# A change to a kernel

A Trainium2 kernel in raw Bass. Each change is traced through the code before it is run; then its result is given, and at the end why.

## The inputs

From the reference program:

~~~python
kernel_name = 'mk_decoder_preln_d1_seqx_r8_259a26'
~~~

The reference program's inputs, by name, type and shape:

~~~text
x: float32 [32, 64, 256]
ctx_2048: float32 [32, 64, 256]
L0_attn_Wq: float32 [256, 256]
L0_attn_Wk: float32 [256, 256]
L0_attn_Wv: float32 [256, 256]
L0_attn_Wo: float32 [256, 256]
L0_xattn_Wq: float32 [256, 256]
L0_xattn_bq: float32 [256]
L0_xattn_Wkv: float32 [256, 512]
L0_xattn_bkv: float32 [512]
L0_xattn_Wp: float32 [256, 256]
L0_xattn_bp: float32 [256]
L0_ffn_gate: float32 [8, 256]
L0_ffn_expert_bias: float32 [8]
L0_ffn_w1: float32 [8, 128, 256]
L0_ffn_w2: float32 [8, 256, 128]
L0_ffn_w3: float32 [8, 128, 256]
L0_ffn_shared_w1: float32 [128, 256]
L0_ffn_shared_w2: float32 [256, 128]
L0_ffn_shared_w3: float32 [128, 256]
~~~

## The kernel

This version passes the check below. Parts that the changes do not touch are left out, as marked.

~~~python
from contextlib import ExitStack
import numpy as np
import concourse.bass as bass
from concourse import mybir
F32 = mybir.dt.float32
BF16 = mybir.dt.bfloat16
F16 = mybir.dt.float16
U8 = mybir.dt.uint8
U16 = mybir.dt.uint16
ALU = mybir.AluOpType
ACT = mybir.ActivationFunctionType
AX = mybir.AxisListType
P = 128
D = 256
C = D // P
H = 16
HD = D // H
# ... lines 18 to 21 left out
NTOK = 32 * 64
T = NTOK // P
SEQ = 64
KEYS = 512
HALF = NTOK // 2
RING = 4
# ... lines 28 to 37 left out
    def starts(self):
        return isinstance(self.idx, int) and self.idx == 0
    def exists(self):
        return not isinstance(self.idx, int) or 0 <= self.idx < T
    def starts(self):
        return isinstance(self.idx, int) and self.idx == 0
    def exists(self):
        return not isinstance(self.idx, int) or 0 <= self.idx < T
# ... lines 46 to 62 left out
def layer_kernel(nc, a):
    with ExitStack() as ctx:
        def sb(name, shape, dt=F32):
            return ctx.enter_context(nc.sbuf_tensor(name, shape, dt))
        def sem(name):
            return ctx.enter_context(nc.semaphore(name))
        ident = sb("ident", [P, P])
        ident_bf = sb("ident_bf", [P, P], BF16)
        ident_f16 = sb("ident_f16", [P, P], F16)
# ... lines 72 to 75 left out
        earlier = sb("earlier", [P, E, E])
        neg1024 = sb("neg1024", [P, P], F16)
# ... lines 78 to 84 left out
        w_p = sb("w_p", [P, C, D])
        b_p = sb("b_p", [P, D])
        w_gate = sb("w_gate", [P, C, E])
        b_expert = sb("b_expert", [P, E])
        w_s1 = sb("w_s1", [P, C, F])
        w_s3 = sb("w_s3", [P, C, F])
        w_s2 = sb("w_s2", [F, D])
        w_1 = sb("w_1", [P, E, C, F], BF16)
        w_3 = sb("w_3", [P, E, C, F], BF16)
        w_2 = sb("w_2", [F, E, D], BF16)
        v_max = sb("v_max", [P, C])
        v_scale = sb("v_scale", [P, C])
        v_inv = sb("v_inv", [P, C])
        k_max = sb("k_max", [P, 2 * H])
        k_scale = sb("k_scale", [P, 2 * H])
        k_inv = sb("k_inv", [P, 2 * H])
        k_int = sb("k_int", [P, 2 * H, HD])
        keys = sb("keys", [P, H // 2, NTOK], BF16)
        values = sb("values", [P, T, D], F16)
        values4 = sb("values4", [P, T // 4, D], F16)
        score = sb("score", [P, RING, NTOK])
        low = sb("low", [P, RING, 2])
        exp_bias = sb("exp_bias", [P, RING])
        prob = sb("prob", [P, RING, NTOK], F16)
        prob_t = sb("prob_t", [P, RING, T, P], F16)
# ... lines 110 to 116 stand in the diff
                         for i in range(2))
        prob_sum = sb("prob_sum", [P, 2, H])
        queries = sb("queries", [P, 2, H // 2, P], BF16)
        q_neg = sb("q_neg", [P, 2, H])
        x_in = sb("x_in", [P, 2, D])
        x_one = sb("x_one", [P, 2, D])
        x_two = sb("x_two", [P, D])
        x_out = sb("x_out", [P, D])
        stats = sb("stats", [P, 3, 6])
        mean_var = sb("mean_var", [P, 3, 2])
        var_eps = sb("var_eps", [P, 3])
        rstd = sb("rstd", [P, 3])
        shift = sb("shift", [P, 3])
        normed = sb("normed", [P, 3, D])
        normed_t = sb("normed_t", [P, 3, C, P])
        qk = sb("qk", [P, 2 * H, HD])
        qk_sin = sb("qk_sin", [P, 2 * H, HD])
        qk_rot = sb("qk_rot", [P, 2 * H, HD])
        v_tok = sb("v_tok", [P, H, HD])
        product = sb("product", [P, 2, G, H, HD])
        folded = sb("folded", [P, 2, G, H, HD // 2])
        hs = sb("hs", [P, H, H])
        hs_max = sb("hs_max", [P, H])
        hs_exp = sb("hs_exp", [P, H, H])
        hs_sum = sb("hs_sum", [P, H])
# ... lines 142 to 149 left out
        q_parts = sb("q_parts", [P, H, 4, HD], BF16)
        sum_inv = sb("sum_inv", [P, H])
        xo = sb("xo", [P, H, HD])
        xo_t = sb("xo_t", [P, C, P])
        gate_exp = sb("gate_exp", [P, E])
        gate = sb("gate", [P, 4, E])
        ahead = sb("ahead", [P, E, E])
        beats = sb("beats", [P, E, E])
        ties = sb("ties", [P, E, E])
        routed_gate = sb("routed_gate", [P, E])
        routed_both = sb("routed_both", [P, 2, E * D], BF16)
        routed = routed_both[:, 0, :].rearrange("p (e d) -> p e d", e=E)
        routed_t = routed_both[:, 1, :].rearrange("p (e c q) -> p e c q", e=E, c=C)
        k_parts = routed_both[:].rearrange("p r (a h b d) -> p r a h b d", a=2, h=H, b=4)
        shared_tanh = sb("shared_tanh", [F, P])
        shared_h = sb("shared_h", [F, P])
        tanh = sb("tanh", [F, EG, P])
        expert_h = sb("expert_h", [F, E, P], BF16)
        ps_score = ctx.enter_context(nc.psum_tensor("ps_score", [P, 2, 2, KEYS], F32))
        ps_pv = ctx.enter_context(nc.psum_tensor("ps_pv", [P, 512], F32))
        bank = {n: ctx.enter_context(nc.psum_tensor(f"ps_{n}", [P, 512], F32)) for n in (5, 6, 7)}
        bank_bf = {n: bank[n][:, :].bitcast(BF16) for n in bank}
        qkv_loaded = sem("qkv_loaded")
        kv_loaded = sem("kv_loaded")
        cond_loaded = [sem(f"cond_loaded{i}") for i in range(T // 4)]
        w_loaded = sem("w_loaded")
# ... lines 176 to 181 stand in the diff
        k_chain = sem("k_chain")
        k_high = sem("k_high")
        k_rested = sem("k_rested")
        k_mid = sem("k_mid")
        k_split = sem("k_split")
        k_turned = sem("k_turned")
        keys_ready = sem("keys_ready")
        vt_product = sem("vt_product")
        vt_kept = sem("vt_kept")
        v_chain = sem("v_chain")
        v_turned = sem("v_turned")
        values_ready = sem("values_ready")
        values_added = sem("values_added")
        score_made = sem("score_made")
        score_kept = sem("score_kept")
        bias_ready = sem("bias_ready")
        prob_ready = sem("prob_ready")
        prob_turned = [sem(f"prob_turned{i}") for i in range(RING)]
        pv_done = sem("pv_done")
        x_loaded = [sem(f"x_loaded{i}") for i in range(2)]
        ln_stat = [sem(f"ln_stat{i}") for i in range(3)]
        ln_scaled = [sem(f"ln_scaled{i}") for i in range(3)]
        ln_done = [sem(f"ln_done{i}") for i in range(3)]
        ln_turned = [sem(f"ln_turned{i}") for i in range(3)]
        ln_kept = [sem(f"ln_kept{i}") for i in range(3)]
        qkv_made = sem("qkv_made")
        qkv_kept = sem("qkv_kept")
# ... lines 209 to 219 left out
        one_done = sem("one_done")
# ... lines 221 to 224 left out
        q_kept = sem("q_kept")
# ... lines 226 to 253 left out
        def _(sp):
            def load_x(t):
                if (due := (t + -1).due(1)) is not None:
                    sp.wait_ge(one_done, due)
# ... lines 258 to 261 left out
            for buf, name in ((ident, "ident"), (w_qkv, "w_qkv"), (rope_cos, "rope_cos"), (rope_sin, "rope_sin")):
                sp.dma_start(buf[:], a[name]).then_inc(qkv_loaded, 16)
# ... lines 264 to 278 left out
                sp.wait_ge(out_done, t.count(1, 1))
                sp.sem_inc(settled, 1)
                sp.dma_start(a["out"][bass.ds(t.idx, 1)].rearrange("o p d -> (o p) d"), x_out[:]
                             ).then_inc(stored, 16)
            def body(t):
                for h in range(H):
                    if h == 9 and (t + 3).exists():
                        load_x(t + 3)
                    if t.exists():
                        sp.wait_ge(prob_ready, t.count(H, h + 1))
                        sp.sem_inc(settled, 1)
                        if (due := t.due(H, h - RING + 1)) is not None:
                            sp.wait_ge(pv_done, due)
                            sp.sem_inc(settled, 1)
                        sp.dma_start_transpose(prob_t[:, h % RING], prob[:, h % RING, :]
                                               ).then_inc(prob_turned[h % RING], 16)
                    if h == 2 and (t + -2).exists():
                        store(t + -2)
            load_x(Tile(2, 2, 0))
            sp.wait_ge(v_turned, T // 4)
            sp.wait_ge(stage_cast, 3)
            over_tiles(sp, body)
            sp.wait_ge(stored, 16 * T)
        @block.gpsimd
        def _(pool):
# ... lines 304 to 314 stand in the diff
                if (due := t.due(1)) is not None:
                    pool.wait_ge(ln_done[kind], due)
                    pool.sem_inc(settled, 1)
                pool.tensor_scalar(var_eps[:, kind:kind + 1], mean_var[:, kind, 1:2], EPS, None, ALU.add
                    ).then_inc(ln_scaled[kind], 1)
                pool.wait_ge(ln_scaled[kind], t.count(3, 1))
                pool.sem_inc(settled, 1)
                pool.tensor_tensor(rstd[:, kind:kind + 1], var_eps[:, kind:kind + 1], minus_half[:],
                                   ALU.pow).then_inc(ln_scaled[kind], 1)
                pool.wait_ge(ln_scaled[kind], t.count(3, 2))
                pool.sem_inc(settled, 1)
                pool.tensor_scalar(shift[:, kind:kind + 1], mean_var[:, kind, 0:1],
                                   rstd[:, kind:kind + 1], -1.0, ALU.mult, ALU.mult
                    ).then_inc(ln_scaled[kind], 1)
            def add_bias(t):
                pool.wait_ge(ln_done[1], t.count(1, 1))
                pool.sem_inc(settled, 1)
                pool.tensor_tensor(x_one[:, t.par, :], x_one[:, t.par, :], b_p[:], ALU.add).then_inc(bias_added, 1)
            def choose(t):
                pool.wait_ge(gate_scored, t.count(2, 2))
                pool.sem_inc(settled, 1)
                if (due := t.due(E)) is not None:
                    pool.wait_ge(routed_done, due)
                    pool.sem_inc(settled, 1)
                sig, biased, rank = gate[:, 1, :], gate[:, 2, :], gate[:, 3, :]
# ... lines 340 to 372 left out
            def rope(t):
                pool.wait_ge(qkv_kept, t.count(2, 1))
# ... lines 375 to 409 left out
            def value_products(j, t):
                if j == 0:
                    pool.wait_ge(hs_exped, t.count(1, 1))
                    pool.sem_inc(settled, 1)
                    pool.wait_ge(qkv_kept, t.count(2, 2))
                    pool.sem_inc(settled, 1)
                pr = hs_exp[:, G * j:G * j + G, :]
                v = v_tok[:].rearrange("p t d -> p d t")
                fold(G + j, t, pr.unsqueeze(2).to_broadcast([P, G, HD, H]),
                     v.unsqueeze(1).to_broadcast([P, G, HD, H]))
            def body(t):
                a, n, m = t + 2, t + 1, t + -1
                for h in range(H):
                    if a.exists() and h == 0 and not t.starts():
                        ln_scale(0, a)
                    if n.exists() and h in (0, 1):
                        value_products(h + 2, n)
                    if a.exists() and h == 3:
                        rope(a)
                    if m.exists() and h == 4:
                        ln_scale(2, m)
                    if a.exists() and 5 <= h < 9:
                        score_products(h - 5, a)
                    if m.exists() and h == 7:
                        choose(m)
                    if n.exists():
                        if h == (7 if t.starts() else 6):
                            ln_scale(1, n)
                        if h == 9:
                            add_bias(n)
                    if a.exists() and h >= 14:
# ... lines 441 to 446 stand in the diff
            for j in range(G):
                value_products(j, first)
                if j == 1:
                    ln_scale(0, second)
            pool.wait_ge(k_split, T // 2)
            pool.memset(prob[:, 2:4], 1024.0).then_inc(prob_set, 1)
            ln_scale(1, first)
            pool.wait_ge(w_loaded, 16 * 11)
            rope(second)
            add_bias(first)
            for j in range(G):
                score_products(j, second)
            ln_scale(0, Tile(2, 2, 0))
            for j in range(2):
                value_products(j, second)
            over_tiles(pool, body)
        @block.scalar
        def _(act):
            act.wait_ge(qkv_loaded, 16 * 4)
            act.copy(ident_bf[:], ident[:]).then_inc(ident_cast, 1)
            act.copy(ident_f16[:], ident[:]).then_inc(ident_cast, 1)
            def keep_keys(t):
                act.wait_ge(k_turned, t + 1)
                act.copy(keys[:, :, P * t:P * t + P], ps_pv[:, :].bitcast(BF16).rearrange("p (a q) -> p a q", a=H // 2)
                         ).then_inc(keys_ready, 1)
            def high_part_of_keys(u):
                r = u % 2
                act.wait_ge(k_chain, 6 * (u + 1))
# ... lines 475 to 481 stand in the diff
                r = u % 2
                act.wait_ge(k_rested, u + 1)
                act.copy(k_parts[:, r, :, :, 1, :].rearrange("p a h d -> p (a h) d"), k_rest[:, r]
                         ).then_inc(k_mid, 1)
            def bias_values(u):
                act.wait_ge(vt_product, u + 1)
                c, q = u // 4, u % 4
                act.activation(v_t[:, c, KEYS * q:KEYS * q + KEYS], ps_score[:, 1, u % 2, :], ACT.Identity,
                               bias=b_v[:, c:c + 1]).then_inc(vt_kept, 1)
            def keys_and_values(u):
                if 2 <= u:
                    keep_keys(2 * (u - 2))
                if u < T // 2:
                    bias_values(u)
                if 2 <= u:
                    keep_keys(2 * (u - 2) + 1)
                if u < T // 2:
                    high_part_of_keys(u)
                if 1 <= u <= T // 2:
                    middle_part_of_keys(u - 1)
            def keep_values(w):
                act.wait_ge(v_turned, w + 1)
                act.copy(values[:, 4 * w:4 * w + 4, :].rearrange("p a d -> p (a d)"),
                         ps_score[:, w // 2, w % 2, :].bitcast(F16)).then_inc(values_ready, 1)
# ... lines 506 to 511 left out
            def ln_keep(kind, t):
                act.wait_ge(ln_turned[kind], t.count(1, 1))
                if (due := t.due((2, 1, 1)[kind])) is not None:
                    act.wait_ge((qkv_made, xq_made, shared_made)[kind], due)
                act.copy(normed_t[:, kind].rearrange("p c q -> p (c q)"), bank[5][:, 0:D]).then_inc(ln_kept[kind], 1)
            def keep_qkv(i, t):
                act.wait_ge(qkv_made, t.count(2, i + 1))
                if i == 0:
                    if (due := t.due(4)) is not None:
                        act.wait_ge(rope_done, due)
                    act.copy(qk[:].rearrange("p h d -> p (h d)"), bank[6][:, :]).then_inc(qkv_kept, 1)
                else:
                    if (due := t.due(8)) is not None:
                        act.wait_ge(multiplied, due)
                    act.copy(v_tok[:].rearrange("p h d -> p (h d)"), bank[7][:, 0:D]).then_inc(qkv_kept, 1)
# ... lines 527 to 538 left out
            def keep_queries(t):
                act.wait_ge(q_turned, t.count(1, 1))
                if (due := (t + -1).due(2 * H)) is not None:
                    act.wait_ge(score_made, due)
                act.copy(queries[:, t.par].rearrange("p a q -> p (a q)"), bank_bf[5]).then_inc(q_kept, 1)
            def exp_head(h, t):
# ... lines 545 to 553 left out
                act.activation(prob[:, s, :].bitcast(U8)[:, 0::2], score[:, s, :], ACT.Exp,
# ... lines 555 to 590 left out
            def body(t):
                a, n, m, o = t + 2, t + 1, t + -1, t + -2
                late = 2 if t.starts() else 0
                for h in range(H):
# ... lines 595 to 598 left out
                    if a.exists():
                        if h == 1:
                            ln_apply(0, x_in[:, a.par, :], a)
                        if h == 2:
                            ln_keep(0, a)
# ... lines 604 to 611 left out
                    if m.exists():
                        if h == 8:
                            ln_apply(2, x_two[:], m)
                        if h == 9:
                            ln_keep(2, m)
                        if h == 10:
                            gate_and_shared(m)
                    if n.exists():
                        if h == 10 + late:
                            ln_apply(1, x_one[:, n.par, :], n)
                        if h == 11 + late:
                            ln_keep(1, n)
                    if m.exists() and h in (11, 12):
                        route(h - 11, m)
                    if n.exists() and h == 13 + late:
                        keep_queries(n)
                    if m.exists() and h in (13, 14):
                        keep_routed(h - 13, m)
                    if a.exists() and h == 14:
                        head_exp(a)
                    if m.exists() and h == 15:
                        hidden_tanh(0, m)
                    if t.exists():
                        exp_head(h, t)
            first, second = Tile(0, 0, 0), Tile(1, 1, 1)
            ln_apply(0, x_in[:, 0, :], first)
            ln_keep(0, first)
            keep_qkv(0, first)
            keep_qkv(1, first)
            act.wait_ge(kv_loaded, 16 * 3)
            for u in range(T // 2 + 2):
                if u == 4:
                    head_exp(first)
                if u == T // 2:
                    ln_apply(0, x_in[:, 1, :], second)
# ... lines 647 to 659 stand in the diff
            def quantise_keys(u):
                r = u % 2
                kp = ps_score[:, 0, r, :].rearrange("p (h d) -> p h d", d=HD)
                dve.wait_ge(k_product, u + 1)
                step = Tile(u, u, 0)
                dve.tensor_reduce(k_max[:], kp, AX.X, ALU.max, apply_absolute_value=True
                    ).then_inc(k_chain, 1)
                dve.wait_ge(k_chain, step.count(6, 1))
                dve.tensor_scalar(k_scale[:], k_max[:], 1.0 / 127.0, FLOOR, ALU.mult, ALU.max
                    ).then_inc(k_chain, 1)
                dve.wait_ge(k_chain, step.count(6, 2))
                dve.reciprocal(k_inv[:], k_scale[:]).then_inc(k_chain, 1)
                dve.wait_ge(k_chain, step.count(6, 3))
                dve.tensor_tensor(k_int[:], kp, over(k_inv[:], HD), ALU.mult).then_inc(k_chain, 1)
                dve.wait_ge(k_chain, step.count(6, 4))
                dve.tensor_scalar(k_int[:], k_int[:], MAGIC, MAGIC, ALU.add, ALU.subtract
                    ).then_inc(k_chain, 1)
                dve.wait_ge(k_chain, step.count(6, 5))
                if u - 1 > 0:
                    dve.wait_ge(k_high, u - 1)
                dve.tensor_tensor(k_deq[:, r], k_int[:], over(k_scale[:], HD), ALU.mult
                    ).then_inc(k_chain, 1)
                dve.wait_ge(k_chain, step.count(6, 6))
            def rest_of_keys(u):
                r = u % 2
# ... lines 685 to 687 left out
                dve.tensor_tensor(k_rest[:, r], k_deq[:, r],
                                  k_parts[:, r, :, :, 0, :].rearrange("p a h d -> p (a h) d"),
                                  ALU.subtract).then_inc(k_rested, 1)
            def low_part_of_keys(u):
                r = u % 2
                dve.wait_ge(k_mid, u + 1)
                dve.tensor_tensor(k_parts[:, r, :, :, 2, :].rearrange("p a h d -> p (a h) d"), k_rest[:, r],
                                  k_parts[:, r, :, :, 1, :].rearrange("p a h d -> p (a h) d"),
# ... lines 696 to 728 left out
            def add_values():
                dve.wait_ge(values_ready, T // 4)
                dve.wait_ge(k_product, T // 2)
                dve.wait_ge(vt_product, T // 2)
                v = values[:].rearrange("p (a b) d -> p a b d", b=2)
                dve.tensor_tensor(values2, v[:, :, 0, :], v[:, :, 1, :], ALU.add).then_inc(values_added, 1)
                dve.wait_ge(values_added, 1)
                v = values2.rearrange("p (a b) d -> p a b d", b=2)
                dve.tensor_tensor(values4[:], v[:, :, 0, :], v[:, :, 1, :], ALU.add).then_inc(values_added, 1)
# ... lines 738 to 775 left out
            def add_one(t):
# ... lines 777 to 780 left out
                dve.tensor_tensor(x_one[:, t.par, :], x_in[:, t.par, :], bank[7][:, 0:D], ALU.add).then_inc(one_done, 1)
            def largest_query(t):
                dve.wait_ge(xq_made, t.count(1, 1))
                dve.tensor_reduce(q_max[:], heads(bank[6][:, 0:D]), AX.X, ALU.max, apply_absolute_value=True
                                  ).then_inc(q_chain, 1)
            def quantise_queries(t):
                dve.wait_ge(q_chain, t.count(6, 1))
                dve.tensor_scalar(q_scale[:], q_max[:], HD ** -0.5 / 127.0, FLOOR, ALU.mult, ALU.max).then_inc(q_chain, 1)
                dve.wait_ge(q_chain, t.count(6, 2))
                dve.reciprocal(q_inv[:], q_scale[:]).then_inc(q_chain, 1)
                if (due := (t + -1).due(2 * H)) is not None:
                    dve.wait_ge(score_kept, due)
                dve.tensor_scalar(q_neg[:, t.par, :], q_scale[:], -1.0, None, ALU.mult).then_inc(q_chain, 1)
                dve.wait_ge(q_chain, t.count(6, 4))
                dve.scalar_tensor_tensor(out=q_float[:], in0=heads(bank[6][:, 0:D]), scalar=HD ** -0.5,
                                         in1=over(q_inv[:], HD), op0=ALU.mult, op1=ALU.mult).then_inc(q_chain, 1)
                dve.wait_ge(q_chain, t.count(6, 5))
                if (due := t.due(1)) is not None:
                    dve.wait_ge(q_turned, due)
                dve.tensor_scalar(q_parts[:, :, 0:3, :], q_float[:].unsqueeze(2).to_broadcast([P, H, 3, HD]),
                                  MAGIC, MAGIC, ALU.add, ALU.subtract).then_inc(q_chain, 1)
            def keep_scores(h, t):
                s = h % RING
                for i in range(2):
                    dve.wait_ge(score_made, t.count(2 * H, 2 * h + i + 1))
                    if i == 0:
# ... lines 807 to 812 stand in the diff
                        if h == 0:
                            dve.wait_ge(q_chain, t.count(6, 6))
                    dve.tensor_scalar(score[:, s, HALF * i:HALF * i + HALF], ps_score[:, i].rearrange("p b k -> p (b k)"),
                                      q_neg[:, t.par, h:h + 1], None, ALU.mult, ALU.min,
                                      accum_out=low[:, s, i:i + 1]).then_inc(score_kept, 1)
            def bias(h, t):
                dve.wait_ge(score_kept, t.count(2 * H, 2 * h + 2))
                if (due := t.due(H, h - RING + 1)) is not None:
                    dve.wait_ge(prob_ready, due)
                s = h % RING
                dve.tensor_scalar(exp_bias[:, s:s + 1], low[:, s, 0:1], low[:, s, 1:2], LN255, ALU.min, ALU.add
                                  ).then_inc(bias_ready, 1)
            def cross_sum(t):
                dve.wait_ge(prob_ready, t.count(H, H))
                if (due := t.due(2)) is not None:
                    dve.wait_ge(xo_done, due)
                dve.reciprocal(sum_inv[:], prob_sum[:, t.par, :]).then_inc(xo_done, 1)
            def cross_norm(t):
                dve.wait_ge(pv_done, t.count(H, H))
                dve.wait_ge(xo_done, t.count(2, 1))
                if (due := t.due(1)) is not None:
                    dve.wait_ge(xo_turned, due)
                dve.tensor_tensor(xo[:], heads(ps_pv[:, 0:D]), over(sum_inv[:], HD), ALU.mult).then_inc(xo_done, 1)
            def add_two(t):
                dve.wait_ge(xo_projected, t.count(1, 1))
# ... lines 838 to 851 left out
            def silu_mul(t, chain, n, at, out, th, first_, second):
# ... lines 853 to 855 left out
                dve.scalar_tensor_tensor(out=out, in0=th, scalar=0.5, in1=second, op0=ALU.mult, op1=ALU.mult
# ... lines 857 to 872 left out
            def add_out(t):
                dve.wait_ge(moe_made, t.count(1, 1))
                if (due := t.due(16)) is not None:
                    dve.wait_ge(stored, due)
                dve.tensor_tensor(x_out[:], x_two[:], bank[6][:, 0:D], ALU.add).then_inc(out_done, 1)
            def loaded(t):
                dve.wait_ge(x_loaded[t.par], t.pairs(16, 16))
            def body(t):
                a, n, m, o = t + 2, t + 1, t + -1, t + -2
                late = 2 if t.starts() else 0
                for h in range(H):
                    if t.exists():
                        keep_scores(h, t)
                    if a.exists():
                        if h == 0:
                            loaded(a)
                            ln_gather(0, x_in[:, a.par, :], a)
                        if h in (9, 10, 12, 13):
                            reduce_scores((9, 10, 12, 13).index(h), a)
                        if h == 15:
                            sum_scores(a)
                    if m.exists():
                        if h == 3:
                            cross_sum(m)
                        if h == 6:
                            add_two(m)
                    if n.exists():
                        if h in (1, 2) and not t.starts():
                            reduce_values(h, n)
                        if h == 8 + late:
                            add_one(n)
                        if h == 12 + late:
                            largest_query(n)
# ... lines 906 to 911 stand in the diff
                        if h == 1:
                            shift_scores(n)
                        if h == 3:
                            sum_scores(n)
                            invert_sums(n)
                        if 5 <= h < 9:
                            reduce_values(h - 5, n)
                        if h == 8:
                            norm_ho(n)
                    if a.exists() and h == 0:
                        ln_combine(0, a)
# ... lines 923 to 929 stand in the diff
                            cross_norm(m)
                        if h == 6:
# ... lines 932 to 937 stand in the diff
                        if h == 3:
                            norm_ho(n)
                    if n.exists() and h == 8 + late:
                        dve.wait_ge(one_done, n.count(1, 1))
                        ln_gather(1, x_one[:, n.par, :], n)
                    if n.exists() and h == 8 + late:
                        ln_combine(1, n)
                    if m.exists():
                        if h == 10:
                            gate_scores(m)
                        if h == 11:
                            shared_hidden(m)
                    if n.exists() and h == 12 + late:
                        quantise_queries(n)
                    if a.exists():
                        if h == 13:
                            shift_scores(a)
                        if h == 15:
                            invert_sums(a)
                    if m.exists() and h == 15:
                        expert_hidden(0, m)
            first, second = Tile(0, 0, 0), Tile(1, 1, 1)
# ... lines 960 to 965 stand in the diff
                    reduce_scores(0, first)
                if u == 2:
                    reduce_scores(1, first)
                if u == 3:
                    reduce_scores(2, first)
                    reduce_scores(3, first)
                    shift_scores(first)
                if u == 4:
                    sum_scores(first)
                    invert_sums(first)
                if u == 5:
                    value_maxima(0)
                    loaded(second)
                    ln_gather(0, x_in[:, 1, :], second)
                    ln_combine(0, second)
                if 5 <= u < 9:
                    reduce_values(u - 5, first)
                if u == 6:
                    cast_experts(0)
                if u == 8:
                    norm_ho(first)
                    value_maxima(1)
            quantise_values()
            add_one(first)
            dve.wait_ge(one_done, 1)
            ln_gather(1, x_one[:, 0, :], first)
            ln_combine(1, first)
            cast_experts(1)
# ... lines 994 to 1000 stand in the diff
            def product_chunks(out, lhs, rhs, start=True, stop=True):
                for c in range(C):
                    mm = pe.matmul(out, lhs[c], rhs[c], start=start and c == 0, stop=stop and c == C - 1)
                return mm
            def turn_two(out, src):
                for c in range(C):
# ... lines 1007 to 1014 stand in the diff
                for i in range(2):
                    t = 2 * u + i
                    o = ps_score[:, 0, u % 2, D * i:D * i + D]
                    product_chunks(o, [cond_t[:, c, P * t:P * t + P] for c in range(C)],
                                   [w_kv[:, c, 0:D] for c in range(C)], stop=False)
                    mm = pe.matmul(o, ones_row[:], b_k[:], start=False, stop=True)
                mm.then_inc(k_product, 1)
            def value_product(u):
                c, q = u // 4, u % 4
                if u - 1 > 0:
                    pe.wait_ge(vt_kept, u - 1)
                product_chunks(ps_score[:, 1, u % 2, :],
                               [w_kv[:, i, D + P * c:D + P * c + P] for i in range(C)],
                               [cond_t[:, i, KEYS * q:KEYS * q + KEYS] for i in range(C)]).then_inc(vt_product, 1)
            def turn_keys(t):
                if t // 2 + 1 > 0:
                    pe.wait_ge(k_split, t // 2 + 1)
                if t > 0:
                    pe.wait_ge(keys_ready, t)
                for j in range(H // 2):
                    mm = pe.transpose(ps_pv[:, :].bitcast(BF16)[:, P * j:P * j + P],
                                      k_parts[:, t // 2 % 2, t % 2, 2 * j:2 * j + 2].rearrange("p h a d -> p (h a d)"),
                                      ident_bf[:])
                mm.then_inc(k_turned, 1)
# ... lines 1039 to 1047 left out
            def turn_values(w):
# ... lines 1049 to 1051 left out
                out = ps_score[:, w // 2, w % 2, :].bitcast(F16)
# ... lines 1053 to 1058 left out
            def ln_turn(kind, t):
                pe.wait_ge(ln_done[kind], t.count(1, 1))
                if kind == 1:
                    if (due := (t + -1).due(1)) is not None:
                        pe.wait_ge(gate_exped, due)
                turn_two(bank[5], normed[:, kind, :]).then_inc(ln_turned[kind], 1)
            def queries_or_keys(i, t):
                if (due := (t + -3).due(1)) is not None:
                    pe.wait_ge(out_done, due)
                if (due := t.due(2)) is not None:
                    pe.wait_ge(qkv_kept, due)
                pe.wait_ge(ln_kept[0], t.count(1, 1))
                mm = product_chunks(bank[6][:, D * i:D * i + D], [normed_t[:, 0, c, :] for c in range(C)],
                                    [w_qkv[:, c, D * i:D * i + D] for c in range(C)])
                if i == 1:
                    mm.then_inc(qkv_made, 1)
# ... lines 1075 to 1082 left out
            def ho_project(t):
                pe.wait_ge(ho_kept, t.count(1, 1))
                if t.starts():
                    pe.wait_ge(qkv_kept, 2)
                elif (t + 1).exists():
                    pe.wait_ge(qkv_kept, (t + 1).count(2, 2))
                product_chunks(bank[7][:, 0:D], [ho_t[:, c, :] for c in range(C)], [w_o[:, c, :] for c in range(C)]
                               ).then_inc(ho_projected, 1)
            def xq(t):
                pe.wait_ge(ln_kept[1], t.count(1, 1))
                if (due := (t + -1).due(1)) is not None:
                    pe.wait_ge(two_done, due)
                product_chunks(bank[6][:, 0:D], [normed_t[:, 1, c, :] for c in range(C)],
                               [w_xq[:, c, :] for c in range(C)], stop=False)
                pe.matmul(bank[6][:, 0:D], ones_row[:], b_xq[:], start=False, stop=True).then_inc(xq_made, 1)
            def q_turn(t):
                pe.wait_ge(q_chain, t.count(6, 6))
                for j in range(H // 2):
                    mm = pe.transpose(bank_bf[5][:, P * j:P * j + P],
                                      q_parts[:, 2 * j:2 * j + 2].rearrange("p h a d -> p (h a d)"), ident_bf[:])
                mm.then_inc(q_turned, 1)
# ... lines 1104 to 1131 left out
            def xo_project(t):
                pe.wait_ge(xo_kept, t.count(1, 1))
                if (t + 3).exists():
                    pe.wait_ge(qkv_kept, (t + 3).count(2, 1))
# ... lines 1136 to 1139 left out
            def gate_and_shared(t):
# ... lines 1141 to 1143 left out
                if (t + 2).exists():
                    pe.wait_ge(one_done, (t + 2).count(1, 1))
# ... lines 1146 to 1157 left out
                mm.then_inc(routed_turned, 1)
            def experts(i, t):
                b1, b3 = (5, 7)[i], (6, 5)[i]
                pe.wait_ge(routed_kept, t.count(2, i + 1))
                if i == 0:
                    if (t + 2).exists():
                        pe.wait_ge(q_kept, (t + 2).count(1, 1))
                else:
                    pe.wait_ge(hidden_chain, t.count(4, 2))
                for w, b in ((w_1, b1), (w_3, b3)):
                    for e in range(EG):
                        mm = product_chunks(bank[b][:, P * e:P * e + P], [w[:, EG * i + e, c, :] for c in range(C)],
                                            [routed_t[:, EG * i + e, c, :] for c in range(C)])
                mm.then_inc(hidden_made, 1)
            def experts_out(t):
                pe.wait_ge(hidden_chain, t.count(4, 4))
                out = bank[6][:, 0:D]
                pe.matmul(out, shared_h[:], w_s2[:], start=True, stop=False)
                for e in range(E):
                    mm = pe.matmul(out, expert_h[:, e, :], w_2[:, e, :], start=False, stop=(e == E - 1))
                mm.then_inc(moe_made, 1)
            def body(t):
                a, n, m, o = t + 2, t + 1, t + -1, t + -2
                late = 2 if t.starts() else 0
                for h in range(H):
# ... lines 1183 to 1192 stand in the diff
                    if h < LAG and m.exists():
                        times_values(H + h - LAG, m)
                    if t.exists():
                        scores(h, 1, t)
# ... lines 1197 to 1203 stand in the diff
                            ln_turn(0, a)
                        if h in (3, 4):
                            queries_or_keys(h - 3, a)
                        if h in (5, 7):
                            own_values((h - 5) // 2, a)
                    if m.exists():
                        if h == 5:
                            xo_turn(m)
                        if h == 6:
                            xo_project(m)
                    if n.exists():
                        if h == 7 + late:
                            ho_turn(n)
                        if h == 8 + late:
                            ho_project(n)
                    if m.exists():
                        if h == 9:
                            ln_turn(2, m)
                        if h == 10:
                            gate_and_shared(m)
                    if n.exists():
                        if h == 11 + late:
                            ln_turn(1, n)
                        if h == 12 + late:
                            xq(n)
                        if h == 13 + late:
                            q_turn(n)
                    if m.exists():
                        if h in (13, 14):
                            routed_turn(h - 13, m)
                        if h == 15:
                            experts(0, m)
            first, second = Tile(0, 0, 0), Tile(1, 1, 1)
            ln_turn(0, first)
            queries_or_keys(0, first)
            queries_or_keys(1, first)
# ... lines 1240 to 1245 stand in the diff
                keys_and_values(u)
            pe.wait_ge(w_loaded, 16 * 11)
# ... lines 1248 to 1263 stand in the diff
           L0_ffn_w1, L0_ffn_w2, L0_ffn_w3, L0_ffn_shared_w1, L0_ffn_shared_w2, L0_ffn_shared_w3):
    import concourse.bacc as bacc
    from concourse.bass_utils import run_bass_kernel_spmd
    def chunked(w):
        return np.asarray(w).reshape(C, P, -1).transpose(1, 0, 2)
    def experts_in(w):
        return np.asarray(w).reshape(E, F, C, P).transpose(3, 0, 2, 1).reshape(P, E, C * F)
    pos = (np.arange(P) % SEQ).astype(np.float32)
    inv = (1.0 / np.float32(10000.0) ** (np.arange(0, HD, 2, dtype=np.float32) / HD)).astype(np.float32)
    ang = pos[:, None] * inv[None, :]
    cos = np.repeat(np.cos(ang), 2, axis=1).astype(np.float32)
    sin = np.stack([-np.sin(ang), np.sin(ang)], axis=2).reshape(P, HD).astype(np.float32)
    arrays = {
        "x": np.asarray(x).reshape(T, P, D),
        "cond_t": np.asarray(ctx_2048).reshape(T // 4, KEYS, C, P).transpose(0, 3, 2, 1),
        "w_qkv": chunked(np.concatenate([np.asarray(w).T for w in (L0_attn_Wq, L0_attn_Wk, L0_attn_Wv)], axis=1)),
        "w_o": chunked(np.asarray(L0_attn_Wo).T),
        "w_xq": chunked(L0_xattn_Wq),
        "b_xq": np.asarray(L0_xattn_bq).reshape(1, D),
        "w_kv": chunked(L0_xattn_Wkv),
        "b_k": np.asarray(L0_xattn_bkv)[:D].reshape(1, D),
        "b_v": np.asarray(L0_xattn_bkv)[D:].reshape(C, P).T,
        "w_p": chunked(L0_xattn_Wp),
        "b_p": np.broadcast_to(np.asarray(L0_xattn_bp).reshape(1, D), (P, D)),
# ... lines 1288 to 1307 left out
~~~

## The check

Each version is built for the chip and then run in the instruction-level simulator with its race detector on. The run must end, and the outputs must be finite and agree with the reference within bounds. A version can fail by a data race, a semaphore race, a deadlock, NaN or inf, wrong values, a read of memory that it has not written, or a refusal by the build. The simulator fills memory that was never written with NaN and refuses most reads of bytes that still belong to an earlier tile.

## Change 1, to the kernel above

~~~diff
--- before.py
+++ after.py
@@ -110,7 +110,7 @@
         assert RING == 4
         cond_t = score[:, 0:2, :]
         v_t = score[:, 2:4, :]
-        values2 = score[:, 0, 0:NTOK // 2].bitcast(F16).rearrange("p (a d) -> p a d", d=D)
+        values2 = score[:, 3, 0:NTOK // 2].bitcast(F16).rearrange("p (a d) -> p a d", d=D)
         v_tq = prob_t[:, 0:2].rearrange("p r a b -> p r (a b)")
         w_stage = prob_t[:, 2:4].rearrange("p r a b -> p (r a b)").bitcast(F32).rearrange("p (e n) -> p e n", e=E)
         k_deq, k_rest = (prob[:, 2 + i, :].bitcast(F32).rearrange("p (r h d) -> p r h d", r=2, h=2 * H)
@@ -176,6 +176,7 @@
         stage_loaded = sem("stage_loaded")
         stage_cast = sem("stage_cast")
         const_made = sem("const_made")
+        rows_set = sem("rows_set")
         prob_set = sem("prob_set")
         ident_cast = sem("ident_cast")
         k_product = sem("k_product")
@@ -304,11 +305,7 @@
             pool.memset(ones_row[:], 1.0).then_inc(const_made, 1)
             pool.memset(minus_half[:], -0.5).then_inc(const_made, 1)
             pool.memset(neg1024[:], -1024.0).then_inc(const_made, 1)
-            pool.memset(k_parts, 0.0).then_inc(const_made, 1)
-            pool.memset(q_parts[:], 0.0).then_inc(const_made, 1)
-            pool.memset(prob[:, 0:2], 1024.0).then_inc(const_made, 1)
-            pool.wait_ge(const_made, 6)
-            pool.wait_ge(qkv_loaded, 16 * 4)
+            pool.wait_ge(const_made, 3)
             def ln_scale(kind, t):
                 pool.wait_ge(ln_stat[kind], t.count(2, 2))
                 pool.sem_inc(settled, 1)
@@ -441,6 +438,7 @@
                         value_products(h - 14, a)
             first, second = Tile(0, 0, 0), Tile(1, 1, 1)
             ln_scale(0, first)
+            pool.wait_ge(qkv_loaded, 16 * 4)
             rope(first)
             for j in range(G):
                 score_products(j, first)
@@ -475,7 +473,7 @@
                 if 2 * (u - 1) > 0:
                     act.wait_ge(k_turned, 2 * (u - 1))
                 if u == 0:
-                    act.wait_ge(const_made, 6)
+                    act.wait_ge(rows_set, 3)
                 act.copy(k_parts[:, r, :, :, 0, :].rearrange("p a h d -> p (a h) d"), k_deq[:, r]
                          ).then_inc(k_high, 1)
             def middle_part_of_keys(u):
@@ -647,13 +645,15 @@
                 keys_and_values(u)
             keep_ho(first)
             ln_keep(0, second)
-            for w in range(T // 4):
-                keep_values(w)
             ln_apply(1, x_one[:, 0, :], first)
             keep_qkv(0, second)
+            ln_keep(1, first)
+            keep_values(0)
+            keep_values(1)
+            keep_queries(first)
+            keep_values(2)
+            keep_values(3)
             keep_qkv(1, second)
-            ln_keep(1, first)
-            keep_queries(first)
             over_tiles(act, body)
         @block.vector
         def _(dve):
@@ -807,6 +807,7 @@
                         if h == 0:
                             dve.wait_ge(vt_product, T // 2)
                             dve.wait_ge(k_product, T // 2)
+                        if t.starts() and h == 3:
                             dve.wait_ge(values_added, 2)
                         if (due := t.due(H, h - RING + 1)) is not None:
                             dve.wait_ge(prob_ready, due)
@@ -906,6 +907,8 @@
                     if t.exists():
                         bias(h, t)
                     if t.starts():
+                        if h == 0:
+                            add_values()
                         if h < 2:
                             reduce_scores(2 * h, n)
                             reduce_scores(2 * h + 1, n)
@@ -923,7 +926,7 @@
                     if o.exists():
                         if h == 0:
                             expert_hidden(1, o)
-                        if h == 1:
+                        if h == 1 and t.exists():
                             add_out(o)
                     if m.exists():
                         if h == 3:
@@ -932,6 +935,8 @@
                             dve.wait_ge(two_done, m.count(1, 1))
                             ln_gather(2, x_two[:], m)
                             ln_combine(2, m)
+                    if o.exists() and h == 3 and not t.exists():
+                        add_out(o)
                     if n.exists() and not t.starts():
                         if h in (0, 3):
                             reduce_values(h, n)
@@ -960,6 +965,10 @@
             loaded(first)
             ln_gather(0, x_in[:, 0, :], first)
             ln_combine(0, first)
+            dve.memset(k_parts, 0.0).then_inc(rows_set, 1)
+            dve.memset(q_parts[:], 0.0).then_inc(rows_set, 1)
+            dve.memset(prob[:, 0:2], 1024.0).then_inc(rows_set, 1)
+            dve.wait_ge(rows_set, 3)
             for u in range(T // 2 + 2):
                 keys_step(u)
                 if u == 1:
@@ -994,7 +1003,6 @@
             largest_query(first)
             quantise_queries(first)
             cast_experts(2)
-            add_values()
             over_tiles(dve, body)
         @block.tensor
         def _(pe):
@@ -1007,8 +1015,6 @@
                     mm = pe.transpose(out[:, P * c:P * c + P], src[:, P * c:P * c + P], ident[:])
                 return mm
             pe.wait_ge(qkv_loaded, 16 * 4)
-            pe.wait_ge(const_made, 6)
-            pe.wait_ge(ident_cast, 2)
             def key_product(u):
                 if 6 * (u - 1) - 2 > 0:
                     pe.wait_ge(k_chain, 6 * (u - 1) - 2)
@@ -1183,10 +1189,10 @@
                     if t.starts() and h == 0:
                         pe.wait_ge(keys_ready, T)
                         pe.wait_ge(stage_cast, 3)
-                        pe.wait_ge(values_ready, T // 4)
                     if t.exists():
                         scores(h, 0, t)
                     if t.starts() and h == LAG:
+                        pe.wait_ge(values_ready, T // 4)
                         pe.wait_ge(values_added, 2)
                     if h >= LAG and t.exists():
                         times_values(h - LAG, t)
@@ -1197,7 +1203,7 @@
                     if o.exists():
                         if h == 0:
                             experts(1, o)
-                        if h == 1:
+                        if h == (1 if t.exists() else 3):
                             experts_out(o)
                     if a.exists():
                         if h == 2:
@@ -1240,6 +1246,8 @@
             own_values(0, first)
             own_values(1, first)
             pe.wait_ge(kv_loaded, 16 * 3)
+            pe.wait_ge(const_made, 3)
+            pe.wait_ge(ident_cast, 2)
             for u in range(T // 2 + 2):
                 if u < T // 4:
                     pe.wait_ge(cond_loaded[u], 16)
@@ -1248,16 +1256,16 @@
             ho_turn(first)
             ho_project(first)
             ln_turn(0, second)
+            queries_or_keys(0, second)
+            queries_or_keys(1, second)
+            ln_turn(1, first)
+            pe.wait_ge(qkv_kept, 3)
+            xq(first)
             for w in range(T // 4):
                 turn_values(w)
-            pe.wait_ge(one_done, 1)
-            queries_or_keys(0, second)
-            queries_or_keys(1, second)
+            q_turn(first)
             own_values(0, second)
             own_values(1, second)
-            ln_turn(1, first)
-            xq(first)
-            q_turn(first)
             over_tiles(pe, body)
 def kernel(x, ctx_2048, L0_attn_Wq, L0_attn_Wk, L0_attn_Wv, L0_attn_Wo, L0_xattn_Wq, L0_xattn_bq,
            L0_xattn_Wkv, L0_xattn_bkv, L0_xattn_Wp, L0_xattn_bp, L0_ffn_gate, L0_ffn_expert_bias,
~~~

### Trace

1. The diff, in order.
 - `values2` moves from `score[:, 0]` to `score[:, 3]`.
 - New semaphore `rows_set`.
 - Pool loses three memsets (`k_parts`, `q_parts`, `prob[:, 0:2]`) and its waits `const_made, 6` and `qkv_loaded`; it gains `const_made, 3`, and `qkv_loaded` before `rope(first)`.
 - Scalar waits `rows_set, 3` at u == 0, and its prologue tail is reordered around `keep_values`.
 - Vector moves the `values_added` wait to h == 3, calls `add_values()` inside the first tile's h == 0, moves `add_out` in the drain trips, and takes the three memsets.
 - Tensor moves the `const_made` and `ident_cast` waits later, moves `values_ready` from h == 0 to h == LAG, moves `experts_out` in drain trips, and reorders its prologue tail (`turn_values`, `xq`, `q_turn`, `own_values`), dropping `one_done, 1` and adding `qkv_kept, 3`.

2. Are the moved memsets visible before use? Vector issues three, each `.then_inc(rows_set, 1)`, and waits for 3 before `keys_step(0)`. Scalar's first write of `k_parts` waits `rows_set, 3`, and its later writes to `prob[:, 0:2]` follow on its queue. Vector's own writes to `q_parts` and the low key parts follow its own wait. `turn_keys` waits `k_split`, which descends from those writes, and `q_turn` waits `q_chain`. A Vector memset of SBUF is legal. Names and counts agree: 3 increments, waits of 3.

3. Constants: only `ones_row`, `minus_half` and `neg1024` remain, so `const_made` ends at 3. Pool needs `minus_half` in `ln_scale` and waits 3 first. Tensor's prologue before the moved wait runs `ln_turn`, `queries_or_keys` and `own_values`; the printed ones use `ident` and `w_qkv`, under `qkv_loaded, 16 * 4`. `key_product`, the first printed use of `ones_row`, follows the moved wait. `rope(first)` reads the sin and cos tables after the moved `qkv_loaded` wait. This closes.

4. `values2` at `score[:, 3, 0:1024]` holds 2048 F16 elements per partition over `v_t` chunk 1. `add_values` waits `values_ready, 4`, after quantising and turning have ended, so the old `v_t` is dead. `keep_scores` for h = 0, 1, 2 writes slots 0, 1, 2; slot 3 is first written at h == 3, behind `values_added, 2`. Slots 0 and 1 held `cond_t`, whose readers are covered by `vt_product` and `k_product` at h == 0. No overlap remains.

5. Does `add_values` inside the tile loop deadlock? Vector reaches it after both halves of head 0 and `bias(0)`. It waits for four `keep_values`, all in Scalar's prologue, fed by `turn_values` in Tensor's prologue. Tensor waits `values_added, 2` only at h == LAG. None of these prologue steps needs Vector's tile 0 to advance past h == 0, so the printed lines form no cycle.

6. Prologue banks. `queries_or_keys(·, second)` fills bank 6 and waits `ln_kept[0]`, so `ln_turn(1, first)` may overwrite bank 5. `xq(first)` writes bank 6 after `qkv_kept, 3`, which is the copy of bank 6 by `keep_qkv(0, second)`. `q_turn` writes bank 5 after `xq` has waited `ln_kept[1]`. The dropped `one_done` is implied by `ln_done[1]` in `ln_turn(1, first)`: its chain gathers `x_one` after `one_done`. Sound as printed.

7. Now `ps_score`. `turn_values(w)` writes and `keep_values(w)` reads `ps_score[:, w // 2, w % 2, :]`: w = 0, 1 are the two banks of half 0, and w = 2, 3 the two banks of half 1. `keep_scores` reads `ps_score[:, i]`, so `scores(h, i, t)` fills half i. The old code put `pe.wait_ge(values_ready, T // 4)` at h == 0, before any score. The new code has it only `if t.starts() and h == LAG`. What orders the early scores behind the copies?

8. Half 0: Scalar now runs `keep_values(0)`, `keep_values(1)`, `keep_queries(first)`, `keep_values(2)`, `keep_values(3)`. Scores read `queries`, so a wait for `q_kept` 1 is needed there. The Trainium skill gives Scalar's queue as strict FIFO, so that count follows copies 0 and 1. `scores(0, 0)` on half 0 is covered, given that wait.

9. Half 1: at t = 0, h = 0 Tensor issues `scores(0, 0)`, skips `times_values` (h is below LAG and m = -1 does not exist), then issues `scores(0, 1)`. `q_kept` = 1 says nothing about `keep_values(2)` and `keep_values(3)`, which are behind it on Scalar. `values_ready` may be 2 when `q_kept` reaches 1. Could Tensor have met something later on Scalar's queue? Between `q_turn` and the loop stand `own_values(0, second)` and `own_values(1, second)`. `keep_qkv(1, second)`, which would prove the copies done, itself waits on what `own_values` makes, so `own_values` cannot wait on it. `keys_ready, T` comes from the key loop earlier on Scalar, and `stage_cast, 3` from the expert casts. Vector's `score_kept` is no help: its head 0 wait is on `vt_product`, `k_product` and `q_chain`, and its count of 1 does not descend from copies 2 and 3.

10. The body of `scores` is among the lines left out. It is unchanged, and in the earlier version the explicit h == 0 wait supplied this order. As printed, the matmul of head 0, half 1 writes banks that Scalar is still copying. After `q_kept`, Tensor needs only the matmuls of half 0, while Scalar has two copies of 1024 F16 elements each. By the Trainium skill's 0.833 ns per element on Scalar, each takes about 1 µs, so the overlap is likely in time as well as unordered. The skill also says that a TensorE write against a ScalarE read in one bank and quadrant is a collision.

11. Drain trips: `experts_out(o)` moves to h == 3 and `add_out(o)` to h == 3 where t does not exist. `experts_out` waits `hidden_chain`, fed by `expert_hidden(1, o)` at h == 0; `add_out` waits `moe_made`. `cross_norm(m)` precedes it and needs `pv_done`, which does not depend on `add_out`. SP's `store` waits `out_done`. No cycle appears.

12. Weighing: the memsets, `values2`, the constants and the drain close on printed lines. The unclosed place is `ps_score[:, 1]` in the first tile, where `scores(0, 1)` has lost `values_ready, T // 4` while copies 2 and 3 moved behind `keep_queries`. The forecast is a race between Tensor's write and Scalar's read of those PSUM banks, met at head 0 of tile 0, with the unseen body of `scores` the remaining doubt.

Verdict before the run: it fails with a data race (chance of passing: 15 in 100).

### Result

The version failed with a data race.

~~~text
PsumBankConflict: PSUM bank conflict (core 0): PE WRITE(ps_score) and the earlier Activation READ(ps_score) both use PSUM bank 2, partitions 0-31, and nothing orders them: the earlier instruction is Activation instruction #57 and engine PE is only synchronized with Activation instructions through #56.
Prior Instruction I-2355 : ACT TensorCopy wait:S[v_turned]>=3 out=[dt.float16@values_set+2048:[[4096, 128], [1, 1024]]] in=[dt.float16@ps_score_set+2048:[[4096, 128], [1, 1024]]]  update:S[values_ready]++1
Current Instruction I-6143 :  PE Matmult wait:S[q_kept]>=1 out=[dt.float32@ps_score_set+1024:[[2048, 128], [1, 512]]] in=[dt.bfloat16@keys_set+1024:[[16384, 48], [1, 512]], dt.bfloat16@queries_set:[[2048, 48], [1, 128]]] start_tensor_calc=True stop_tensor_calc=True tile_size=(64, 128) tile_position=(0, 0) 
~~~

## Trying a fix

Step 9 found it. The PE matmul carrying `q_kept` >= 1 writes PSUM bank 2, half 1; Activation #57 is `keep_values(2)`, after `keep_queries(first)`, #56. A repair must make Tensor wait for `values_ready` 4 before `scores(0, 1)`; there, `scores(0, 0)` still starts early.

~~~diff
--- before.py
+++ after.py
@@ -1199,4 +1199,6 @@
                     if h < LAG and m.exists():
                         times_values(H + h - LAG, m)
+                    if t.starts() and h == 0:
+                        pe.wait_ge(values_ready, T // 4)
                     if t.exists():
                         scores(h, 1, t)
~~~

The wait counts all four copies, so both banks of half 1 are free, while half 0 stays ordered by `q_kept`. Every `turn_values` precedes the loop and Scalar's copies need nothing from tile 0, so no deadlock should arise. The main doubt is a hidden second fault: in the drain, `add_out(o)` now follows `cross_norm(m)`, and `xo_project(m)` likely reuses bank 6 under a wait in left-out lines. Chance of passing: 84 in 100.

The patched version passed the check.

The run confirms the order for half 1 in the simulator; the patched version was not run on a chip. The patch cures the fault and leaves `scores(0, 0)` free to run before copies 2 and 3 are done. It holds `scores(0, 1)` and all that follows it on Tensor, such as `scores(1, 0)` on half 0, behind all four copies. The wait is not the only repair, as the "must" above has it: `keep_queries(first)` placed after all four copies would order half 1 through `q_kept`. The `values_ready` wait at `h == LAG` is now redundant. That `q_kept` orders half 0, and the forecast's wait in `xo_project`, were guesses at left-out lines.

## Why change 1 failed

The deciding rule is that of the message: two accesses by different engines to one PSUM bank and quadrant need an order. The earlier kernel had it more than once, among others by the `values_ready` wait at `h == 0`, and by a Scalar order with all four copies before `keep_queries(first)`. If the write and the read coincide on trn2, they collide and the read mostly gets wrong data; if the write comes first, it replaces uncopied values.

The trace in hindsight. The forecast was right. Steps 7 to 9 decided it, and they hold: step 9's "`values_ready` may be 2 when `q_kept` reaches 1" is exactly the gap that the message shows.

Step 8's wait for `q_kept` was inferred because the body of `scores` is left out. The message shows that wait on a matmul of half 1; for `scores(0, 0)` it stays inferred. Step 9's exclusion of `own_values` as a hidden order is settled by the message. Step 5's and step 11's freedom from deadlock, and step 6's bank order, are borne out by the patched version passing with those lines unchanged, in the simulator only.

To carry over. When a producer's copies are reordered around another instruction on its queue and a consumer's wait for them moves later, check which copies the consumer's remaining wait covers, bank by bank, before its first write to those PSUM banks.
